# Reordering the Vector engine's prologue work (scaling, low parts, first rotations) ahead of the attention slots

A Trainium2 kernel in raw Bass, reviewed for correctness before it was run.

## The reference

~~~python
import numpy as np
import jax
import jax.numpy as jnp
def _softmax(x, axis=-1):
    return jax.nn.softmax(x, axis=axis)
def _gelu(x):
    return jax.nn.gelu(x, approximate=True)
def _silu(x):
    return jax.nn.silu(x)
def _sigmoid(x):
    return jax.nn.sigmoid(x)
def _layernorm(x, axis=-1, eps=1e-05):
    m = jnp.mean(x, axis=axis, keepdims=True)
    v = jnp.var(x, axis=axis, keepdims=True)
    return (x - m) / jnp.sqrt(v + eps)
def _scatter_add(tgt, idx, src, axis=0):
    return tgt.at[idx].add(src)
def _segment_sum(src, seg, n):
    return jax.ops.segment_sum(src, seg, n)
kernel_name = 'mk_seq_postln_d1_jaxref_r8_bbc902'
def setup_inputs(seed: int=0):
    np.random.seed(seed)
    _w = jnp.asarray
    def _L0_attn_setup():
        import jax, jax.numpy as jnp
        import numpy as np
        B, N, D = (4, 256, 128)
        H, HD = (16, 64)
        MAX_SEQ = 512
        INNER = H * HD
        def _rope_tables(n, head_dim):
            inv_freq = 1.0 / 10000.0 ** (jnp.arange(0, head_dim, 2, dtype=jnp.float32) / head_dim)
            pos = jnp.arange(n, dtype=jnp.float32)
            ang = pos[:, None] * inv_freq[None, :]
            return (jnp.sin(ang), jnp.cos(ang))
        key = jax.random.key(seed)
        ks = jax.random.split(key, 5)
        s = 0.02
        return {'x': jax.random.normal(ks[0], (B, N, D), dtype=jnp.float32), 'ln_gamma': jnp.ones((D,), jnp.float32), 'ln_beta': jnp.zeros((D,), jnp.float32), 'w_qkv': jax.random.normal(ks[1], (D, 3 * INNER), dtype=jnp.float32) * s, 'w_out': jax.random.normal(ks[2], (INNER, D), dtype=jnp.float32) * s, 'b_out': jnp.zeros((D,), jnp.float32)}
    _L0_attn_in = _L0_attn_setup()
    def _L0_ffn_setup():
        import jax, jax.numpy as jnp
        import numpy as np
        TOPK = 4
        key = jax.random.key(seed)
        ks = jax.random.split(key, 9)
        B, T, D = (4, 256, 128)
        E, H = (32, 128)
        HS = H * TOPK
        s = lambda k, shape, fan: jax.random.normal(k, shape, dtype=jnp.float32) / np.sqrt(fan)
        return {'x': jax.random.normal(ks[0], (B, T, D), dtype=jnp.float32), 'router_w': s(ks[1], (E, D), D), 'router_bias': jnp.zeros((E,), dtype=jnp.float32), 'gate_w': s(ks[2], (E, H, D), D), 'up_w': s(ks[3], (E, H, D), D), 'down_w': s(ks[4], (E, D, H), H), 'sgate_w': s(ks[5], (HS, D), D), 'sup_w': s(ks[6], (HS, D), D), 'sdown_w': s(ks[7], (D, HS), HS)}
    _L0_ffn_in = _L0_ffn_setup()
    _d = {'L0_attn_x': _L0_attn_in['x'], 'L0_attn_ln_gamma': _L0_attn_in['ln_gamma'], 'L0_attn_ln_beta': _L0_attn_in['ln_beta'], 'L0_attn_w_qkv': _L0_attn_in['w_qkv'], 'L0_attn_w_out': _L0_attn_in['w_out'], 'L0_attn_b_out': _L0_attn_in['b_out'], 'L0_ffn_router_w': _L0_ffn_in['router_w'], 'L0_ffn_router_bias': _L0_ffn_in['router_bias'], 'L0_ffn_gate_w': _L0_ffn_in['gate_w'], 'L0_ffn_up_w': _L0_ffn_in['up_w'], 'L0_ffn_down_w': _L0_ffn_in['down_w'], 'L0_ffn_sgate_w': _L0_ffn_in['sgate_w'], 'L0_ffn_sup_w': _L0_ffn_in['sup_w'], 'L0_ffn_sdown_w': _L0_ffn_in['sdown_w']}
    _x0 = _d['L0_attn_x']
    _d['L0_attn_x'] = jax.random.normal(jax.random.fold_in(jax.random.key(seed), 1), (4, 512, 128), dtype=_x0.dtype)
    del _x0
    return _d
def reference(L0_attn_x, L0_attn_ln_gamma, L0_attn_ln_beta, L0_attn_w_qkv, L0_attn_w_out, L0_attn_b_out, L0_ffn_router_w, L0_ffn_router_bias, L0_ffn_gate_w, L0_ffn_up_w, L0_ffn_down_w, L0_ffn_sgate_w, L0_ffn_sup_w, L0_ffn_sdown_w):
    def _L0_attn_ref(x, ln_gamma, ln_beta, w_qkv, w_out, b_out):
        import jax, jax.numpy as jnp
        import numpy as np
        B, N, D = (4, 256, 128)
        H, HD = (16, 64)
        MAX_SEQ = 512
        INNER = H * HD
        def _rope_tables(n, head_dim):
            inv_freq = 1.0 / 10000.0 ** (jnp.arange(0, head_dim, 2, dtype=jnp.float32) / head_dim)
            pos = jnp.arange(n, dtype=jnp.float32)
            ang = pos[:, None] * inv_freq[None, :]
            return (jnp.sin(ang), jnp.cos(ang))
        b, n, d = x.shape
        mu = jnp.mean(x, axis=-1, keepdims=True)
        var = jnp.var(x, axis=-1, keepdims=True)
        xn = (x - mu) / jnp.sqrt(var + 1e-05) * ln_gamma + ln_beta
        qkv = xn @ w_qkv
        q, k, v = jnp.split(qkv, 3, axis=-1)
        def to_heads(t):
            return t.reshape(b, n, H, HD).transpose(0, 2, 1, 3)
        q, k, v = (to_heads(q), to_heads(k), to_heads(v))
        sin, cos = _rope_tables(n, HD)
        sin = sin[None, None]
        cos = cos[None, None]
        half = HD // 2
        def rotate(t):
            t1, t2 = (t[..., :half], t[..., half:])
            return jnp.concatenate([t1 * cos - t2 * sin, t2 * cos + t1 * sin], axis=-1)
        qr, kr = (rotate(q), rotate(k))
        scale = HD ** (-0.5)
        scores = jnp.einsum('bhid,bhjd->bhij', qr, kr) * scale
        probs = jax.nn.softmax(scores, axis=-1)
        out = jnp.einsum('bhij,bhjd->bhid', probs, v)
        out = out.transpose(0, 2, 1, 3).reshape(b, n, INNER)
        return out @ w_out + b_out
    def _L0_ffn_ref(x, router_w, router_bias, gate_w, up_w, down_w, sgate_w, sup_w, sdown_w):
        import jax, jax.numpy as jnp
        import numpy as np
        TOPK = 4
        B, T, D = x.shape
        flat = x.reshape(B * T, D)
        logits = flat.astype(jnp.float32) @ router_w.T + router_bias
        scores = jax.nn.softmax(logits, axis=-1)
        topk_scores, topk_idx = jax.lax.top_k(scores, TOPK)
        topk_scores = topk_scores / jnp.clip(topk_scores.sum(axis=-1, keepdims=True), 1e-12, None)
        h = jax.nn.silu(jnp.einsum('nd,ehd->neh', flat, gate_w)) * jnp.einsum('nd,ehd->neh', flat, up_w)
        expert_out = jnp.einsum('neh,edh->ned', h, down_w)
        sel = jnp.take_along_axis(expert_out, topk_idx[:, :, None], axis=1)
        out = (sel * topk_scores.astype(flat.dtype)[:, :, None]).sum(axis=1)
        out = out + jax.nn.silu(flat @ sgate_w.T) * (flat @ sup_w.T) @ sdown_w.T
        return out.reshape(B, T, D)
    x = L0_attn_x
    x = _layernorm(x + _L0_attn_ref(x, L0_attn_ln_gamma, L0_attn_ln_beta, L0_attn_w_qkv, L0_attn_w_out, L0_attn_b_out), axis=-1)
    x = _layernorm(x + _L0_ffn_ref(x, L0_ffn_router_w, L0_ffn_router_bias, L0_ffn_gate_w, L0_ffn_up_w, L0_ffn_down_w, L0_ffn_sgate_w, L0_ffn_sup_w, L0_ffn_sdown_w), axis=-1)
    return x
_drawn_inputs = setup_inputs
def setup_inputs(seed=0):
    import zlib
    import numpy as np
    out = dict(_drawn_inputs(seed))
    spreads = {'L0_attn_ln_gamma': (1.0, 0.2),
     'L0_attn_ln_beta': (0.0, 0.1),
     'L0_attn_b_out': (0.0, 0.1),
     'L0_ffn_router_bias': (0.0, 0.1)}
    factors = {}
    for name, (base, spread) in spreads.items():
        noise = np.random.default_rng([zlib.crc32(name.encode()), seed]).standard_normal(out[name].shape)
        drawn = base * np.exp(spread * noise) if base else spread * noise
        out[name] = jnp.asarray(drawn.astype(out[name].dtype))
    for name, factor in factors.items():
        out[name] = (out[name] * factor).astype(out[name].dtype)
    return out
~~~

## The kernel before

This version passed the check below.

Parts that the change does not touch are left out, as marked.

~~~python
from contextlib import ExitStack
import numpy as np
import concourse.bass as bass
from concourse import mybir
F32 = mybir.dt.float32
F32R = mybir.dt.float32r
ALU = mybir.AluOpType
ACT = mybir.ActivationFunctionType
AX_X = mybir.AxisListType.X
P = 128
BATCH, SEQ, D = 4, 512, 128
HEADS, HEAD_DIM = 16, 64
TILES = SEQ // P
PAIRS = HEADS // 2
HEAD_SLOTS = BATCH * HEADS
GROUPS = PAIRS // 2
EXPERTS, HIDDEN, TOP_K = 32, 128, 4
SHARED = 4
BLOCKS = EXPERTS + SHARED
ITEMS = BLOCKS * BATCH
PLAIN = SHARED * BATCH
EPS = 1e-5
HALF = HEAD_DIM // 2
# ... lines 24 to 37 left out
def layer_program(nc, x, gamma, beta, wqk, wv, wout, bout, rope, router_w, router_b, ffn_w, weight_store, out):
    with ExitStack() as ctx:
        def sb(name, shape, dt=F32):
            return ctx.enter_context(nc.sbuf_tensor(name, shape, dt))
        def sem(name):
            return ctx.enter_context(nc.semaphore(name))
        psum = ctx.enter_context(nc.psum_tensor("psum", [P, 8, 512], F32))
# ... lines 45 to 84 left out
        SENT = EXPERTS + 4
# ... lines 86 to 172 left out
        LATE_CONSTS = 16 * 4
        block = ctx.enter_context(nc.Block())
        def wait_up_used(eng, k):
            if isinstance(k, int) and k < PLAIN:
                positive(eng, hidden_w_done, k + 1)
            else:
                eng.wait_ge(hidden_done, k + 1 - PLAIN)
        def rotate(eng, m, w, buf, before):
            done = (q_flat_done, k_flat_done)[m]
            eng.wait_ge(done, w + 1)
# ... lines 183 to 423 left out
                          xT_lo[:, b, :]).then_inc(upped, 1)
                if live(-2):
                    r2 = (r - 2) % 8
                    par2, b2 = r2 // 4, r2 % 4
                    first = isinstance(k, int) and k - 2 < BATCH
                    last = isinstance(k, int) and k - 2 >= ITEMS - BATCH
                    pe.wait_ge(hidden_lo_done, k - 2 + 1)
                    three(psum[:, b2, :], ffn_hi[:, par2, 2, :], ffn_lo[:, par2, 2, :], hidden_hi[:, r2 % 2, :],
                          hidden_lo[:, r2 % 2, :], start=first, stop=last).then_inc(downed, 1)
                if plain:
                    if k == 4:
                        router_logits()
                    if k == 12:
                        turn_weights(0)
                        turn_weights(1)
                    if k == 13:
                        turn_weights(2)
                        turn_weights(3)
            run_slots(pe, ffn_slot, ITEMS, 0, 2, peeled=3)
            pe.wait_ge(hidden_w_done, ITEMS)
            for b in range(BATCH):
                pe.wait_ge(ffn_y_out, b + 1)
                turn_back(b)
        @block.scalar
        def _(act):
            def norm_std(norm, b):
                act.wait_ge(var_done, BATCH * norm + b + 1)
                if norm == 0 and b == 0:
                    act.wait_ge(eps_set, 1)
                nc.scalar.activation(std[:, tiles_of(b), :], mean_var[:, tiles_of(b), 1:2], ACT.Sqrt,
                                     bias=eps_c[:, 0:1]).then_inc(std_done, 1)
            def high_part(norm, b):
                act.wait_ge(xT_done, BATCH * norm + b + 1)
                nc.scalar.activation(xT_hi[:, b, :], xT[:, b, :], ACT.Copy).then_inc(xT_hi_done, 1)
            def take_turned(b):
                act.wait_ge(norm_turned, BATCH + b + 1)
                nc.scalar.activation(xT[:, b, :], psum[:, b, :], ACT.Copy).then_inc(xT_done, 1)
                high_part(1, b)
            def keep_v(g, b, half):
                act.wait_ge(v_projected[half], 4 * g + b + 1)
                tiles = slice(2 * half, 2 * half + 2)
                v = psum[:, 6, :].rearrange("p (i o s d) -> p i o s d", i=2, o=2, s=2)
                if half == 0:
                    positive(act, v_lo_done, 8 * g + b - 3)
                    positive(act, mixed, 64 * g + 8 * b - 24)
                nc.scalar.activation(v_kept[:, TILES * b + 2 * half:TILES * b + 2 * half + 2, :]
                                     .rearrange("p i (s d) -> p i s d", s=2), v[:, :, 1, :, :], ACT.Copy)\
                    .then_inc(v_keeping, 1)
                nc.scalar.activation(v_parts[:, b, :, tiles, 0:HEAD_DIM].rearrange("p s i d -> p i s d"),
                                     v[:, :, 0, :, :], ACT.Copy).then_inc((v_half_hi_done, v_hi_done)[half], 1)
            for b in range(1, BATCH):
                act.dma_start(x_tok[:, tiles_of(b), :], x_dram[:, b, :, :]).then_inc(x_in[b], 16)
            for b in range(BATCH):
                norm_std(0, b)
            high_part(0, 0)
            def slot(h, r, live):
                t = 16 * h + r
                for q in range(TILES):
                    c = 4 * t + q
                    if q == 2 and live(-3):
                        act.wait_ge(mixed, 4 * t - 8)
                        positive(act, head_projected, t - 3 - 1)
                        nc.scalar.activation(headT[:, (r - 3) % 2, :], psum[:, 4 + (r - 3) % 2, :], ACT.Copy)\
                            .then_inc(headT_done, 1)
                    if r % 2 == 1 and q == 2 and live(5):
                        w = 8 * h + (r + 5) // 2
                        act.wait_ge(q_projected, w + 1)
                        positive(act, rotated[0], w - 1)
                        nc.scalar.activation(qk_flat[:, (r + 5) // 2 % 2, 0, :], psum[:, 6, :], ACT.Copy).then_inc(q_flat_done, 1)
                    if r % 2 == 0 and q == 0 and live(4):
                        w = 8 * h + (r + 4) // 2
                        act.wait_ge(k_projected, w + 1)
                        positive(act, rotated[1], w - 1)
                        nc.scalar.activation(qk_flat[:, (r + 4) // 2 % 2, 1, :], psum[:, 6, :], ACT.Copy).then_inc(k_flat_done, 1)
                    if isinstance(t, int) and (t, q) == (-4, 1):
                        high_part(0, 1)
                    if r % 2 == 0 and (r + 2) // 2 % 8 < BATCH and q == 2 and live(2):
                        keep_v(h + (r + 2) // 16, (r + 2) // 2 % 4, 0)
                    if r % 2 == 1 and q == 0 and live(1):
                        g, b = h + (r + 1) // 16, (r + 1) // 2 % 4
                        if (r + 1) // 2 % 8 < BATCH:
                            keep_v(g, b, 1)
                        else:
                            act.wait_ge(v_keeping, 8 * g + 2 * b + 2)
                            act.wait_ge(mixed, 64 * g + 8 * b + 8)
                            nc.scalar.activation(v_parts[:, b, :, :, 0:HEAD_DIM].rearrange("p s i d -> p i s d"),
                                                 v_kept[:, tiles_of(b), :].rearrange("p i (s d) -> p i s d", s=2),
                                                 ACT.Copy).then_inc(v_hi_done, 1)
                    if live(-2):
                        act.wait_ge(probs_turned, c - 8 + 1)
                        positive(act, mixed, c - 8 - 3)
                        nc.scalar.activation(probsT_hi[:, q, :], psum[:, 2 + q % 2, :], ACT.Copy)\
                            .then_inc(probsT_hi_done, 1)
                    if live(0):
                        act.wait_ge(maxed, c + 1)
                        if q == 0:
                            positive(act, probs_turned, 4 * t - 12)
                        nc.scalar.activation(probs[:, r % 4, q, :], psum[:, q % 2, :], ACT.Exp,
                                             bias=neg_max[:, r % 4, q:q + 1],
                                             accum_out=row_sum[:, r % 4, q:q + 1]).then_inc(exped, 1)
                if isinstance(t, int):
                    if t in (-3, -2):
                        high_part(0, t + 5)
                    if t == HEAD_SLOTS - 1:
                        norm_std(1, 0)
                        norm_std(1, 1)
                    if t == HEAD_SLOTS + 1:
                        take_turned(0)
                        take_turned(1)
                        norm_std(1, 2)
                    if t == HEAD_SLOTS + 3:
                        take_turned(2)
            run_slots(act, slot, HEAD_SLOTS, 5, 4, body=16)
            norm_std(1, 3)
            def ffn_slot(h, r, live):
                k = 8 * h + r
                if live(0):
                    act.wait_ge(gated, k + 1)
                    wait_up_used(act, k - 2)
                    nc.scalar.activation(silu[:, r % 2, :], psum[:, 4, :], ACT.Silu).then_inc(silu_done, 1)
                if live(-1):
                    act.wait_ge(hidden_w_done, k)
                    positive(act, downed, k - 2)
                    nc.scalar.activation(hidden_hi[:, (r - 1) % 2, :], hidden_w[:, (r - 1) % 2, :], ACT.Copy)\
                        .then_inc(hidden_hi_done, 1)
                if isinstance(k, int):
                    if k == 1:
                        take_turned(3)
                    if k == 6:
                        act.wait_ge(r_step, 3)
                        act.wait_ge(r_sent, 1)
                        nc.scalar.activation(scores_r[:, :, 0:EXPERTS], logits[:], ACT.Exp).then_inc(r_exp, 1)
                    for b in {12: (0, 1), 13: (2, 3)}.get(k, ()):
                        act.wait_ge(weights_turned, b + 1)
                        nc.scalar.activation(weightsT[:, b * SEQ:(b + 1) * SEQ], psum[0:EXPERTS, 7 - b % 2, :], ACT.Copy)\
                            .then_inc(weightsT_copied, 1)
            run_slots(act, ffn_slot, ITEMS, 0, 1, peeled=3)
            for b in range(BATCH):
                act.wait_ge(downed, ITEMS - BATCH + b + 1)
                nc.scalar.activation(yT[:, b, :], psum[:, b, :], ACT.Copy).then_inc(ffn_y_out, 1)
            for b in range(BATCH):
                norm_std(2, b)
        @block.vector
        def _(dve):
            def norm_stats(norm, b):
                for n in range(TILES * b, TILES * (b + 1)):
                    ins = nc.vector.bn_stats(stats[:, n, :], x_tok[:, n, :])
                ins.then_inc(stats_done, 1)
                dve.wait_ge(stats_done, BATCH * norm + b + 1)
                for n in range(TILES * b, TILES * (b + 1)):
                    ins = nc.vector.bn_aggr(mean_var[:, n, :], stats[:, n, :])
                ins.then_inc(var_done, 1)
            def norm_apply(norm, b):
                dve.wait_ge(std_done, BATCH * norm + b + 1)
                nc.vector.reciprocal(std[:, tiles_of(b), :], std[:, tiles_of(b), :]).then_inc(rstd_done, 1)
                dve.wait_ge(rstd_done, BATCH * norm + b + 1)
                for n in range(TILES * b, TILES * (b + 1)):
                    ins = nc.vector.tensor_scalar(normed_tok[:, n, :], x_tok[:, n, :],
                                                  mean_var[:, n, 0:1], std[:, n, :], ALU.subtract, ALU.mult)
                ins.then_inc(normed, 1)
            def add_back(b):
                dve.wait_ge(back_turned, b + 1)
                nc.vector.tensor_tensor(x_tok[:, tiles_of(b), :],
                                        psum[:, 4 + b, :].rearrange("p (i d) -> p i d", i=TILES),
                                        normed_tok[:, tiles_of(b), :], ALU.add).then_inc(summed, 1)
                dve.wait_ge(summed, b + 1)
            nc.vector.memset(eps_c[:], EPS).then_inc(eps_set, 1)
            def first_stats(b):
                dve.wait_ge(x_in[b], 16)
                norm_stats(0, b)
            def scale_turned(b):
                if b == 0:
                    dve.wait_ge(norm_consts_in, 32)
                dve.wait_ge(norm_turned, b + 1)
                nc.vector.tensor_scalar(xT[:, b, :], psum[:, b, :], gamma_c[:, 0:1], beta_c[:, 0:1],
                                        ALU.mult, ALU.add).then_inc(xT_done, 1)
            def low_part(norm, b):
                dve.wait_ge(xT_hi_done, BATCH * norm + b + 1)
                nc.vector.tensor_tensor(xT_lo[:, b, :], xT[:, b, :], xT_hi[:, b, :].bitcast(F32),
                                        ALU.subtract).then_inc(xT_lo_done, 1)
            first_stats(0)
            first_stats(1)
            norm_apply(0, 0)
            first_stats(2)
            first_stats(3)
            scale_turned(0)
            norm_apply(0, 1)
            low_part(0, 0)
            norm_apply(0, 2)
            norm_apply(0, 3)
            def split_v(b, half):
                tiles = slice(2 * half, 2 * half + 2)
                v = psum[:, 6, :].rearrange("p (i o s d) -> p i o s d", i=2, o=2, s=2)
                return nc.vector.tensor_tensor(
                    v_parts[:, b, :, tiles, HEAD_DIM:P].rearrange("p s i d -> p i s d"), v[:, :, 0, :, :],
                    v_parts[:, b, :, tiles, 0:HEAD_DIM].rearrange("p s i d -> p i s d").bitcast(F32), ALU.subtract)
            dve.wait_ge(rope_in, 16)
            dve.wait_ge(ones_set, 1)
            def slot(h, r, live):
                t = 16 * h + r
                if isinstance(t, int) and -4 <= t <= -2:
                    scale_turned(t + 5)
                    if t < -2:
                        low_part(0, t + 5)
                if isinstance(t, int) and t == -4:
                    rotate(dve, 0, 0, 0, 0)
                    rotate(dve, 1, 0, 0, 0)
                for q in range(TILES):
                    c = 4 * t + q
                    if live(0):
                        dve.wait_ge(scored, c + 1)
                        if q == 0:
                            positive(dve, exped, 4 * t - 12)
                        nc.vector.tensor_reduce(neg_max[:, r % 4, q:q + 1], psum[:, q % 2, :], AX_X, ALU.max,
                                                negate=True).then_inc(maxed, 1)
                    if q == 2 and r % 2 == 0 and (r + 2) // 2 % 8 < BATCH and live(2):
                        g, b = h + (r + 2) // 16, (r + 2) // 2 % 4
                        dve.wait_ge(v_half_hi_done, 4 * g + b + 1)
                        split_v(b, 0).then_inc(v_half_lo_done, 1)
                        if isinstance(t, int) and t == -2:
                            low_part(0, t + 5)
                            rotate(dve, 0, 1, 1, 0)
                    if q == 0 and r % 2 == 1 and live(1):
                        w, b = 8 * h + (r + 1) // 2, (r + 1) // 2 % 4
                        dve.wait_ge(v_hi_done, w + 1)
                        if (r + 1) // 2 % 8 < BATCH:
                            split_v(b, 1).then_inc(v_lo_done, 1)
                        else:
                            nc.vector.tensor_tensor(
                                v_parts[:, b, :, :, HEAD_DIM:P].rearrange("p s i d -> p i s d"),
                                v_kept[:, tiles_of(b), :].rearrange("p i (s d) -> p i s d", s=2),
                                v_parts[:, b, :, :, 0:HEAD_DIM].rearrange("p s i d -> p i s d").bitcast(F32),
                                ALU.subtract).then_inc(v_lo_done, 1)
                    if live(-2):
                        dve.wait_ge(probsT_hi_done, c - 8 + 1)
                        nc.vector.tensor_tensor(probsT_lo[:, q, :], psum[:, 2 + q % 2, :],
                                                probsT_hi[:, q, :].bitcast(F32), ALU.subtract)\
                            .then_inc(probsT_lo_done, 1)
                    if q == 0 and live(-1):
                        dve.wait_ge(exped, 4 * t)
                        positive(dve, y_added, t - 4)
                        nc.vector.reciprocal(inv_sum[:, (r - 1) % 4, :], row_sum[:, (r - 1) % 4, :])\
                            .then_inc(inverted, 1)
                    if q == 1 and live(-4):
                        b = (r - 4) // 2 % 4
                        dve.wait_ge(head_projected, t - 3)
                        positive(dve, y_added, t - 4)
                        if isinstance(t, int) and t == 4:
                            dve.wait_ge(resid_done, 1)
                        for i in range(TILES):
                            n = TILES * b + i
                            ins = nc.vector.scalar_tensor_tensor(
                                x_tok[:, n, :], psum[:, 7, i * P:(i + 1) * P], inv_sum[:, (r - 4) % 4, i:i + 1],
                                x_tok[:, n, :], ALU.mult, ALU.add)
                        ins.then_inc(y_added, 1)
                if isinstance(t, int):
                    for b in {HEAD_SLOTS - 3: (0,), HEAD_SLOTS - 1: (1,), HEAD_SLOTS + 1: (2,),
                              HEAD_SLOTS + 3: (3,)}.get(t, ()):
                        dve.wait_ge(y_added, HEAD_SLOTS - 6 + 2 * b)
                        norm_stats(1, b)
                    if t == HEAD_SLOTS:
                        norm_apply(1, 0)
                        norm_apply(1, 1)
                    if t == HEAD_SLOTS + 2:
                        low_part(1, 0)
                        low_part(1, 1)
                        norm_apply(1, 2)
                    if t == HEAD_SLOTS + 3:
                        low_part(1, 2)
            run_slots(dve, slot, HEAD_SLOTS, 5, 4, body=16)
            norm_apply(1, 3)
            step = [0]
            def chain(ins):
                step[0] += 1
                ins.then_inc(r_step, 1)
                dve.wait_ge(r_step, step[0])
            def wide(v):
                return v.rearrange("p (n a) -> p n a", a=1).broadcast_to([P, 16, EXPERTS])
            best, total = row_stat[:, 0, :], row_stat[:, 1, :]
            soft = scores_r[:, :, 0:EXPERTS]
            chosen = weights_tok[:]
            def router(k):
                if k == 5:
                    dve.wait_ge(late_consts_in, LATE_CONSTS)
                    dve.wait_ge(r_logits, 1)
                    chain(nc.vector.tensor_tensor(logits[:], psum[:, 7, :].rearrange("p (n e) -> p n e", e=EXPERTS),
                                                  rbias_row[:].rearrange("p (a e) -> p a e", a=1)
                                                  .broadcast_to([P, 16, EXPERTS]), ALU.add))
                    chain(nc.vector.tensor_reduce(best, logits[:], AX_X, ALU.max))
                    chain(nc.vector.tensor_tensor(logits[:], logits[:], wide(best), ALU.subtract))
                if k == 7:
                    dve.wait_ge(r_exp, 1)
                    chain(nc.vector.tensor_reduce(total, soft, AX_X, ALU.add))
                    chain(nc.vector.reciprocal(total, total))
                    chain(nc.vector.tensor_tensor(soft, soft, wide(total), ALU.mult))
                if k == 8:
                    for n in range(16):
                        ins = nc.vector.max(top8[:, n, :], scores_r[:, n, 0:EXPERTS])
                    chain(ins)
                    chain(nc.vector.memset(top8[:, :, TOP_K:8], -1.0))
                if k == 9:
                    dve.wait_ge(r_sent, 1)
                    for n in range(16):
                        ins = nc.vector.match_replace(marked[:, n, :], top8[:, n, :], scores_r[:, n, :], -2.0)
                    chain(ins)
                if k == 10:
                    chain(nc.vector.scalar_tensor_tensor(chosen, marked[:, :, 0:EXPERTS], -2.0, soft,
                                                         ALU.is_equal, ALU.mult))
                    chain(nc.vector.tensor_reduce(total, chosen, AX_X, ALU.add))
                    chain(nc.vector.tensor_scalar(total, total, 1e-12, None, ALU.max))
                    chain(nc.vector.reciprocal(total, total))
                if k == 11:
                    nc.vector.tensor_tensor(chosen, chosen, wide(total), ALU.mult).then_inc(weights_done, 1)
            def ffn_slot(h, r, live):
                k = 8 * h + r
                plain = isinstance(k, int) and k < PLAIN
                if live(0):
                    dve.wait_ge(silu_done, k + 1)
                    dve.wait_ge(upped, k + 1)
                    if plain:
                        positive(dve, hidden_lo_done, k - 1)
                        nc.vector.tensor_tensor(hidden_w[:, r % 2, :], psum[:, 5, :], silu[:, r % 2, :], ALU.mult)\
                            .then_inc(hidden_w_done, 1)
                    else:
                        nc.vector.tensor_tensor(hidden[:, r % 2, :], psum[:, 5 + r % 2, :], silu[:, r % 2, :], ALU.mult)\
                            .then_inc(hidden_done, 1)
                if live(-1):
                    dve.wait_ge(hidden_hi_done, k)
                    nc.vector.tensor_tensor(hidden_lo[:, (r - 1) % 2, :], hidden_w[:, (r - 1) % 2, :],
                                            hidden_hi[:, (r - 1) % 2, :].bitcast(F32), ALU.subtract)\
                        .then_inc(hidden_lo_done, 1)
                if live(0) and not plain:
                    dve.wait_ge(spread, k + 1 - PLAIN)
                    dve.wait_ge(hidden_done, k + 1 - PLAIN)
                    positive(dve, hidden_lo_done, k - 1)
                    nc.vector.tensor_tensor(hidden_w[:, r % 2, :], weights_wide[r // 4][:, r % 4, :], hidden[:, r % 2, :], ALU.mult)\
                        .then_inc(hidden_w_done, 1)
                if plain:
                    if k == 1:
                        low_part(1, 3)
                    router(k)
            run_slots(dve, ffn_slot, ITEMS, 0, 1, peeled=3)
            for b in range(BATCH):
                add_back(b)
                norm_stats(2, b)
            for b in range(BATCH):
                norm_apply(2, b)
        @block.gpsimd
        def _(pool):
            nc.gpsimd.memset(ident[:], 0.0).then_inc(ident_step, 1)
            pool.wait_ge(ident_step, 1)
            nc.gpsimd.affine_select(out=ident[:], in_=ident[:], compare_op=ALU.not_equal, fill=1.0, base=0,
                                    pattern=[[-1, P]], channel_multiplier=1).then_inc(ident_step, 1)
            nc.gpsimd.memset(scores_r[:, :, EXPERTS:SENT], -1.0).then_inc(r_sent, 1)
            nc.gpsimd.memset(ones_c[:], 1.0).then_inc(ones_set, 1)
            pool.wait_ge(ones_set, 1)
            def split(hi, lo, raw, step, base):
                one = ones_c[:, 0:1]
                if len(raw.shape) == 3:
                    one = one.rearrange("p (a b) -> p a b", a=1)
                nc.gpsimd.tensor_tensor(hi, raw, one.broadcast_to(list(raw.shape)), ALU.mult).then_inc(step, 1)
                pool.wait_ge(step, base + 1)
                return nc.gpsimd.tensor_tensor(lo, raw, hi.bitcast(F32), ALU.subtract)
            def stage_qk(m, n):
                pool.wait_ge(wqk_in, 16 * n + 16)
                positive(pool, (q_projected, k_projected)[m], 4 * n)
                split(wqk_hi[:, m, :], wqk_lo[:, m, :], wqk_raw[:, m, :], wq_step, 2 * n + m)\
                    .then_inc(wq_staged[m], 1)
            def stage_v(g):
                pool.wait_ge(wv_in, 16 * g + 16)
                positive(pool, v_projected[1], 4 * g)
                split(wv_hi[:], wv_lo[:], wv_raw[:], wv_step, g).then_inc(wv_staged, 1)
            stage_qk(0, 0)
            stage_qk(1, 0)
            stage_v(0)
            pool.wait_ge(rope_in, 16)
            def slot(h, r, live):
                t = 16 * h + r
                if isinstance(t, int) and t == -5:
                    pool.wait_ge(late_consts_in, LATE_CONSTS)
                    pool.wait_ge(normed, BATCH)
                    nc.gpsimd.tensor_tensor(x_tok[:], x_tok[:], bout_row[:].rearrange("p (a d) -> p a d", a=1)
                                            .broadcast_to([P, BATCH * TILES, D]), ALU.add).then_inc(resid_done, 1)
                if r % 8 == 2 and live(6):
                    stage_qk(0, 2 * h + (r // 8 + 1))
                    stage_qk(1, 2 * h + (r // 8 + 1))
                if r % 2 == 0 and live(4) and not (isinstance(t, int) and t < -2):
                    w, buf = 8 * h + (r + 4) // 2, (r + 4) // 2 % 2
                    before = 4 * h + (r + 4) // 4
                    if not (isinstance(t, int) and t < 0):
                        rotate(pool, 0, w, buf, before)
                    rotate(pool, 1, w, buf, before)
                if r == 7 and live(9):
                    stage_v(h + 1)
            run_slots(pool, slot, HEAD_SLOTS, 5, 4, body=16)
            def stage_block(h, par):
                e = 2 * h + par
                plain = isinstance(e, int) and e < SHARED
                if isinstance(h, int) and h == 0:
                    pool.wait_ge(late_consts_in, LATE_CONSTS)
                else:
                    pool.wait_ge(ffn_in[par], 16 * h)
                positive(pool, downed, 4 * e - 4)
                if not plain and not isinstance(e, int):
                    pool.wait_ge(row_in[par], 16 * h - 16)
                split(ffn_hi[:, par, :, :], ffn_lo[:, par, :, :], ffn_raw[:, par, :, :], ffn_step, e)\
                    .then_inc(ffn_staged, 1)
                if not plain:
                    if isinstance(e, int):
                        pool.wait_ge(row_in[par], 16 * h - 16)
                    for b in range(BATCH):
                        nc.gpsimd.partition_broadcast(weights_wide[par][:, b, :],
                                                      weight_rows[par][:, SEQ * b:SEQ * (b + 1)]).then_inc(spread, 1)
            stage_block(0, 0)
            stage_block(0, 1)
            def ffn_slot(h, r, live):
                par = r // 4
                if r % 4 == 0 and live(4) and (not isinstance(h, int) or h > 0 or par == 1):
                    if par == 0:
                        stage_block(h, 1)
                    else:
                        stage_block(h + 1, 0)
            run_slots(pool, ffn_slot, ITEMS, 0, 0, peeled=3)
def rope_tables():
    inv_freq = (np.float32(1.0) / np.float32(10000.0) ** (np.arange(0, HEAD_DIM, 2, dtype=np.float32) / np.float32(HEAD_DIM)))
    ang = np.arange(SEQ, dtype=np.float32)[None, :] * inv_freq.astype(np.float32)[:, None]
    cos, sin = np.cos(ang), np.sin(ang)
    cos = np.concatenate([cos] * 4, 0)
# ... lines 852 to 854 left out
def kernel(**inputs):
# ... lines 856 to 885 left out
    args = [nc.dram_tensor(k, v.shape, _mybir.dt.from_np(v.dtype), kind="ExternalInput").ap()
            for k, v in arrays.items()]
    out = nc.dram_tensor("out_0", (BATCH, SEQ, D), _mybir.dt.float32, kind="ExternalOutput").ap()
    weight_store = nc.dram_tensor("weight_store", (EXPERTS, BATCH * SEQ), _mybir.dt.float32, kind="Internal").ap()
# ... lines 890 to 893 left out
~~~

## The change

The change shortens the start of the attention pipeline on the Vector engine. Scaling and low parts for batches 1 and 2 are gathered into slot -4 and interleaved with the first query and key rotations, so that waits on other engines are filled with useful work. Batch 3 is scaled at slot -2, and the second query rotation moves from slot -2 to slot -1, behind the V split that frees PSUM bank 6. The steady-state slots are meant to stay as they were.

~~~diff
--- before.py
+++ after.py
@@ -620,15 +620,17 @@
             dve.wait_ge(rope_in, 16)
             dve.wait_ge(ones_set, 1)
             def slot(h, r, live):
                 t = 16 * h + r
-                if isinstance(t, int) and -4 <= t <= -2:
-                    scale_turned(t + 5)
-                    if t < -2:
-                        low_part(0, t + 5)
                 if isinstance(t, int) and t == -4:
+                    scale_turned(1)
+                    low_part(0, 1)
                     rotate(dve, 0, 0, 0, 0)
+                    scale_turned(2)
                     rotate(dve, 1, 0, 0, 0)
+                    low_part(0, 2)
+                if isinstance(t, int) and t == -2:
+                    scale_turned(3)
                 for q in range(TILES):
                     c = 4 * t + q
                     if live(0):
                         dve.wait_ge(scored, c + 1)
@@ -640,15 +642,16 @@
                         g, b = h + (r + 2) // 16, (r + 2) // 2 % 4
                         dve.wait_ge(v_half_hi_done, 4 * g + b + 1)
                         split_v(b, 0).then_inc(v_half_lo_done, 1)
                         if isinstance(t, int) and t == -2:
-                            low_part(0, t + 5)
-                            rotate(dve, 0, 1, 1, 0)
+                            low_part(0, 3)
                     if q == 0 and r % 2 == 1 and live(1):
                         w, b = 8 * h + (r + 1) // 2, (r + 1) // 2 % 4
                         dve.wait_ge(v_hi_done, w + 1)
                         if (r + 1) // 2 % 8 < BATCH:
                             split_v(b, 1).then_inc(v_lo_done, 1)
+                        if isinstance(t, int) and t == -1:
+                            rotate(dve, 0, 1, 1, 0)
                         else:
                             nc.vector.tensor_tensor(
                                 v_parts[:, b, :, :, HEAD_DIM:P].rearrange("p s i d -> p i s d"),
                                 v_kept[:, tiles_of(b), :].rearrange("p i (s d) -> p i s d", s=2),
~~~

## The check

The check is the build for the chip, then a run in the instruction-level simulator with its race detector on. The run must end, and the outputs must be finite and agree with the reference within bounds. The ways it can end:

A. it passes
B. a data race: two accesses to the same memory (SBUF, PSUM or DRAM) that nothing orders, a PSUM bank conflict among them
C. a semaphore race: a wait that different increments can meet, or an increment or clear that is not ordered with a wait and can change what the wait sees
D. deadlock or hang: instructions wait on each other for ever, whether the build finds the cycle, the simulator stops, or the run times out
E. NaN or inf turns up in an output or on the way
F. wrong values: finite, but they differ from the reference by more than the check allows
G. a read of memory that was never written or still holds another tile's data, or an access out of bounds
H. the build refuses the kernel: no space, an operand or instruction that the hardware rules do not allow, or a check of the builder such as low-precision accumulation
I. the chip stops the program with an error

## The review, before the run

**V low parts (least trusted).** The inserted `if isinstance(t, int) and t == -1:` stands between `if (r + 1) // 2 % 8 < BATCH:` and its `else:`. The `else:` now belongs to the new test. At every odd slot with `live(1)` other than -1, including every trip of the runtime loop where `t` is not an int, the `v_kept` subtraction runs, whether or not `split_v(b, 1)` has just run.

- t = -1, w = 0: `split_v(0, 1)`, then the rotation. One `v_lo_done`, correct.
- t = 1, w = 1: `split_v(1, 1)` increments to 2. The `else` then overwrites all four tiles of `v_parts[:, 1, :, :, HEAD_DIM:P]` and increments to 3.
- t = 3, w = 2: two more, to 5. t = 5, w = 3: to 7.
- w = 4 to 7: one each, as before. From w = 8 the doubling repeats.

Of 32 visits, 16 have w % 8 < 4 and 15 of those are doubled. This gives 47 increments instead of 32.

**Values.** `keep_v` puts `v[:, :, 1]` in `v_kept` and `v[:, :, 0]` in the high half of `v_parts`. After the extra subtraction, high plus low equals `v_kept`, which is the V of pair w + 4. Fifteen of 32 pairs would use the wrong V. Both operands are written by then, so the values are finite.

**PSUM bank 6.** Bank 6 carries the q projection, the k projection and both V halves in turn. For V half 1, ACT reads it in `keep_v(g, b, 1)` and DVE reads it in `split_v(b, 1)`. The increment attached to that DVE read is `v_lo_done`. PE's next projection into bank 6 therefore likely waits for count w + 1.

For w = 2 that is 3, a value already reached at t = 1. PE may then overwrite bank 6 before `split_v(2, 1)` at t = 3 has read it. PE's lines are not shown. A wait on `probsT_lo_done` for a chunk DVE handles after the split would restore order. The mix appears to lag by one or two chunks, so this is not assured. The Trainium skill's PSUM page says two engines on one bank and quadrant collide rather than queue.

**Same-engine write after write.** `split_v(b, 1)` and the extra subtraction write the same bytes of `v_parts` back to back on DVE with no wait. Elsewhere this kernel waits between dependent DVE instructions (`chain`, `rstd_done`, `y_added`). A detector that orders accesses only by semaphores could flag this pair too.

**Other users of `v_lo_done`.** ACT's `positive(act, v_lo_done, 8 * g + b - 3)` passes early. `mixed >= 64 * g + 8 * b - 24` still covers the reuse of `v_kept`. Mixing also needs `probsT_lo_done`, which DVE issues after the extra write, so PE reads of `v_parts` remain ordered.

**Prologue order.**
- `xT_done` and `xT_lo_done` still count batches 0, 1, 2, 3 in order.
- `low_part(0, 2)` at t = -4 waits for ACT's `high_part(0, 2)` after its t = -3 work. That needs q projection 1, whose batch-1 parts DVE has already issued. No cycle is visible.
- `low_part(0, 3)` keeps its place, and `scale_turned(3)` precedes it.

**`rotated[0]`.** DVE increments it for w = 0 and 1, then Pool from w = 2. The w = 1 rotation now follows the `v_lo_done` increment that can release q projection 2. Pool's w = 2 result reuses buffer 0. If `rotate` waits for pair 0 to be scored, DVE's `maxed` at t = 0 lies on that path, after the rotation. The body of `rotate` is hidden, so a small risk stays.

**Shapes, build, hang.** All operand shapes already occur in the kernel. Extra increments cannot starve a `wait_ge`.

Wrong numbers are certain if the run ends. The early `v_lo_done` counts and the unordered double write should stop it sooner as a data race.

A 2%, B 66%, C 4%, D 2%, E 1%, F 23%, G 1%, H 1%, I 0%.

Forecast: B

## The result

The version failed with a semaphore race.

~~~text
SemaphoreRace: Pool (I-9591) increments semaphore 141:k_rope_step from 1 to 2 and is not ordered after DVE (I-7253)'s wait for it >= 1, which can be met by DVE (I-7251) (incremented it to 1) and also by this update: on hardware the wait may pass after either.
~~~

## The repair

A later version passed the same check. Against the failing version:

~~~diff
--- before.py
+++ after.py
@@ -643,26 +643,26 @@
                         dve.wait_ge(v_half_hi_done, 4 * g + b + 1)
                         split_v(b, 0).then_inc(v_half_lo_done, 1)
                         if isinstance(t, int) and t == -2:
                             low_part(0, 3)
                     if q == 0 and r % 2 == 1 and live(1):
                         w, b = 8 * h + (r + 1) // 2, (r + 1) // 2 % 4
                         dve.wait_ge(v_hi_done, w + 1)
                         if (r + 1) // 2 % 8 < BATCH:
                             split_v(b, 1).then_inc(v_lo_done, 1)
-                        if isinstance(t, int) and t == -1:
-                            rotate(dve, 0, 1, 1, 0)
                         else:
                             nc.vector.tensor_tensor(
                                 v_parts[:, b, :, :, HEAD_DIM:P].rearrange("p s i d -> p i s d"),
                                 v_kept[:, tiles_of(b), :].rearrange("p i (s d) -> p i s d", s=2),
                                 v_parts[:, b, :, :, 0:HEAD_DIM].rearrange("p s i d -> p i s d").bitcast(F32),
                                 ALU.subtract).then_inc(v_lo_done, 1)
+                        if isinstance(t, int) and t == -1:
+                            rotate(dve, 0, 1, 1, 0)
                     if live(-2):
                         dve.wait_ge(probsT_hi_done, c - 8 + 1)
                         nc.vector.tensor_tensor(probsT_lo[:, q, :], psum[:, 2 + q % 2, :],
                                                 probsT_hi[:, q, :].bitcast(F32), ALU.subtract)\
                             .then_inc(probsT_lo_done, 1)
                     if q == 0 and live(-1):
                         dve.wait_ge(exped, 4 * t)
                         positive(dve, y_added, t - 4)
                         nc.vector.reciprocal(inv_sum[:, (r - 1) % 4, :], row_sum[:, (r - 1) % 4, :])\
@@ -807,18 +807,22 @@
                     pool.wait_ge(normed, BATCH)
                     nc.gpsimd.tensor_tensor(x_tok[:], x_tok[:], bout_row[:].rearrange("p (a d) -> p a d", a=1)
                                             .broadcast_to([P, BATCH * TILES, D]), ALU.add).then_inc(resid_done, 1)
                 if r % 8 == 2 and live(6):
                     stage_qk(0, 2 * h + (r // 8 + 1))
                     stage_qk(1, 2 * h + (r // 8 + 1))
                 if r % 2 == 0 and live(4) and not (isinstance(t, int) and t < -2):
                     w, buf = 8 * h + (r + 4) // 2, (r + 4) // 2 % 2
                     before = 4 * h + (r + 4) // 4
+                    if isinstance(t, int) and t == -2:
+                        pool.wait_ge(rotated[1], 1)
+                    if isinstance(t, int) and t == 0:
+                        pool.wait_ge(rotated[0], 2)
                     if not (isinstance(t, int) and t < 0):
                         rotate(pool, 0, w, buf, before)
                     rotate(pool, 1, w, buf, before)
                 if r == 7 and live(9):
                     stage_v(h + 1)
             run_slots(pool, slot, HEAD_SLOTS, 5, 4, body=16)
             def stage_block(h, par):
                 e = 2 * h + par
                 plain = isinstance(e, int) and e < SHARED
~~~

## Which parts matter

Each of these was run through the same check:

- only the part of the repair at lines 652 to 653 (from `if isinstance(t, int) and t == -1:`) of the failing version: failed with a semaphore race, as before
- only the part of the repair at lines 660 to 660 (from `if live(-2):`) of the failing version: failed with a semaphore race, as before
- only the part of the repair at lines 816 to 816 (from `if not (isinstance(t, int) and t < 0):`) of the failing version: failed with a data race ("RaceCondition: Single-core race (core 0) / WRITE(v_parts) without proper synchronization with prior op WRITE(v_parts) which is DVE instruction #85, but this WRITE is only synchronized with DVE instructions through #83. / Prior Instruction I-7291 : DVE TensorTensor wait:S[v_hi_done]>=2 out=[dt.float32r@v_parts_set+1344:[[4096, 128], [128, 2], [512, 2], [1, 64]]] in=[dt.float32@psum_set+3072:[[4096, 128], [256, 2], [1, 128]], dt.float32@v_parts_set+1280:[[4096, 128], [128, 2], [512, 2], [1, 64]]] op=AluOpType.subtract  update:S[v_lo_done]++1")
- the repair without its part at lines 652 to 653 (from `if isinstance(t, int) and t == -1:`) of the failing version: failed with a data race ("RaceCondition: Single-core race (core 0) / READ(qk_flat) without proper synchronization with prior op WRITE(qk_flat) which is DVE instruction #79, but this READ is only synchronized with DVE instructions through #77. / Prior Instruction I-7280 : DVE TensorTensor wait:S[q_swapped1]>=64 out=[dt.float32@qk_flat_set+1024:[[2048, 128], [1, 512]]] in=[dt.float32@qk_flat_set+1024:[[2048, 128], [1, 512]], dt.float32@rope_sb_set:[[2048, 128], [1, 512]]] op=AluOpType.mult ")
- the repair without its part at lines 660 to 660 (from `if live(-2):`) of the failing version: deadlocked ("DeadlockException: Deadlock detected! / simulate(): machine quiescent with 22 timeline(s) still parked — deadlock: /   core 0 I-106: parked on SemWait { wait: SyncWait { sync_type: semaphore, id: 146, ant_name: Some("q_rotated"), wait_mode: sem_ge_imm, wait_value: Some(2), wait_reg: None }, receive_overhead_ns: 0 }")
- the repair without its part at lines 816 to 816 (from `if not (isinstance(t, int) and t < 0):`) of the failing version: failed with a semaphore race, as before

## Why

**What the message names.** Semaphore `k_rope_step` counts a step inside `rotate` for the key side. The body of `rotate` is mostly left out. The callers show who uses it:

- DVE rotates a key only once, at t = -4: `rotate(dve, 1, 0, 0, 0)`. This matches I-7251 raising the count to 1 and I-7253 waiting for >= 1.
- Pool takes keys from w = 1. Slots below -2 are excluded by `not (isinstance(t, int) and t < -2)`, so its first key rotation is at t = -2. That gives I-9591's increment from 1 to 2.

If Pool's increment can land while DVE is still at its wait, the wait can be met by either engine.

**What had ordered them.** The older version carried the order indirectly, through `xT_done`.

1. At t = -4 DVE issued both rotations. Only at t = -3 did it run `scale_turned(2)`, the third increment of `xT_done`.
2. ACT ends slot -3 with `high_part(0, 2)`, which waits for `xT_done` >= 3.
3. ACT at t = -2, q = 0 copies key pair 1 and raises `k_flat_done` to 2.
4. Pool's `rotate` opens with `eng.wait_ge(done, w + 1)`, here `k_flat_done` >= 2.

So Pool came after the waits in DVE's key rotation. The change puts `scale_turned(2)` before `rotate(dve, 1, 0, 0, 0)`. The third `xT_done` increment then no longer says that DVE has passed its wait. ACT's `positive(act, rotated[1], w - 1)` asks for 0 at w = 1, so it adds nothing.

**The query side** has the same shape. `rotate(dve, 0, 1, 1, 0)` moved from before to after `split_v(0, 1)`, whose `v_lo_done` probably releases bank 6 for query projection 2 (PE's lines are left out). ACT's guard at w = 2 asks only `rotated[0]` >= 1, which w = 0 already met.

**The repair.** The two waits at 816 remove the reported fault. `pool.wait_ge(rotated[1], 1)` orders Pool's first key rotation after DVE's. `pool.wait_ge(rotated[0], 2)` does the same for queries. Without this part the semaphore race stays. With it alone the check gets past the semaphore race and reports a data race. These are real ordering edges, a cure, provided `rotated` is raised at the end of `rotate`. The two waits were not run apart; the message is about keys, so the first wait answers it.

**A second fault.** The new `if isinstance(t, int) and t == -1:` took over the `else:` of `if (r + 1) // 2 % 8 < BATCH:`. From t = 1 on, the `v_kept` subtraction also runs after `split_v`. With only the 816 part, the check stops there. The prior write waits for `v_hi_done` >= 2, which is w = 1 at t = 1. Its output offset 1344 = 1024 + 256 + 64 is `split_v(1, 1)`.

Parts 652–653 and 660 together move the rotation behind the `else` and cure this. They do nothing for the semaphore race, since the two together, without the 816 part, still show it.

- Without 652–653 the rotation is issued twice at t = -1, and the check reports a race on `qk_flat`.
- Without 660 it is never issued, and a wait for `q_rotated` >= 2 parks. In Pool's code the new wait stands before `rotate(pool, 0, w, buf, before)`. DVE has raised the count only for w = 0, and the next increment lies behind the wait. The message does not say which engine runs I-106.

Moving `scale_turned(2)` back behind the key rotation might also clear the key race; not run.

## On a chip

The tool message says that on hardware DVE's wait may pass after either increment; if Pool's came first, DVE could go on before its own result had landed, and the Trainium skill's page "VectorE: DVE Perf Modes" measured stale reads for unguarded same-engine read-after-write. Nothing shown says how often Pool would get there first. By the code, the misplaced `else` would also give wrong V in 15 of 32 pairs.

## The review in hindsight

The review found a real fault, the captured `else:`, and named the unordered double write. The run with only the 816 part stops on that pair, so letter B would have been right had the semaphore race not been reported first.

It missed the reported race in "Prologue order". There it checked that counts still rise in order and that "No cycle is visible", but did not ask what the old position of `scale_turned(2)` had ordered. The printed lines show the chain: third `xT_done`, `high_part(0, 2)`, key copy w = 1, `k_flat_done`, Pool's `rotate`. They also show that `rotate` for m = 1 passes from DVE at t = -4 to Pool at t = -2.

It did examine the query hand-over and named `rotated[0]` as raised by DVE and then Pool, but it weighed the reuse of buffer 0 and not which engine's increment could meet a wait, and it gave C 4%. `k_rope_step` itself is in lines left out, so its name could not be read. The printed `split` shows the same step-counter habit.

## What to carry to other kernels

When work moves within one engine's program, list every increment that moves with it and every one it moves past, and follow each to the waits on other engines that got an ordering from it by accident. For a helper that two engines call in turn and that counts on one semaphore, check that the second engine's increments are ordered after the first engine's waits; here an explicit wait on `rotated` served, where the older version had only an indirect order. In Python, an `if` inserted between an `if` and its `else` at the same indentation takes the `else`; recount increments for trips where the new test is false. A first reported fault can hide a second one, as the run with the waits alone showed.
